# Layer-norm sums of the second norm moved from TensorE to GpSimd, and the two LoRA down-projection terms summed before their matmul

A Trainium2 kernel in raw Bass, reviewed for correctness before it was run.

## The reference

~~~python
import numpy as np
import jax
import jax.numpy as jnp
def _softmax(x, axis=-1):
    return jax.nn.softmax(x, axis=axis)
def _gelu(x):
    return jax.nn.gelu(x, approximate=True)
def _silu(x):
    return jax.nn.silu(x)
def _sigmoid(x):
    return jax.nn.sigmoid(x)
def _layernorm(x, axis=-1, eps=1e-05):
    m = jnp.mean(x, axis=axis, keepdims=True)
    v = jnp.var(x, axis=axis, keepdims=True)
    return (x - m) / jnp.sqrt(v + eps)
def _scatter_add(tgt, idx, src, axis=0):
    return tgt.at[idx].add(src)
def _segment_sum(src, seg, n):
    return jax.ops.segment_sum(src, seg, n)
kernel_name = 'mk_adaln_d1_jaxref_r8_4649f5'
def setup_inputs(seed: int=0):
    np.random.seed(seed)
    _w = jnp.asarray
    def _L0_attn_setup():
        import math
        import jax, jax.numpy as jnp
        import numpy as np
        HIDDEN = 256
        NUM_HEADS = 32
        HEAD_DIM = HIDDEN // NUM_HEADS
        NUM_BLOCKS = 4
        INTER = 2 * HIDDEN
        EPS = 1e-05
        ROPE_THETA = 10000.0
        def _rmsnorm(x, w):
            var = jnp.mean(x * x, axis=-1, keepdims=True)
            return x * jax.lax.rsqrt(var + EPS) * w
        def _rope_cache(seq_len, dim, theta, scale):
            inv_freq = 1.0 / theta ** (jnp.arange(0, dim, 2, dtype=jnp.float32) / dim)
            t = jnp.arange(seq_len, dtype=jnp.float32) / scale
            freqs = jnp.outer(t, inv_freq)
            emb = jnp.concatenate([freqs, freqs], axis=-1)
            return (jnp.cos(emb), jnp.sin(emb))
        def _apply_rope(x, cos, sin):
            d2 = x.shape[-1] // 2
            x1, x2 = (x[..., :d2], x[..., d2:])
            rot = jnp.concatenate([-x2, x1], axis=-1)
            return x * cos[None, None] + rot * sin[None, None]
        key = jax.random.key(seed)
        ks = jax.random.split(key, 6)
        B, S = (2, 256)
        sc = 0.02
        return {'x': jax.random.normal(ks[0], (B, S, HIDDEN), jnp.float32), 'attn_norm_w': jnp.ones((HIDDEN,), jnp.float32), 'ffn_norm_w': jnp.ones((HIDDEN,), jnp.float32), 'w_qkv': jax.random.normal(ks[1], (3 * HIDDEN, HIDDEN), jnp.float32) * sc, 'w_o': jax.random.normal(ks[2], (HIDDEN, HIDDEN), jnp.float32) * sc, 'w_up': jax.random.normal(ks[3], (2 * INTER, HIDDEN), jnp.float32) * sc, 'w_down': jax.random.normal(ks[4], (HIDDEN, INTER), jnp.float32) * sc}
    _L0_attn_in = _L0_attn_setup()
    def _L0_ffn_setup():
        import jax, jax.numpy as jnp
        import numpy as np
        B, S, D = (4, 256, 256)
        DFF = 704
        E, K, R = (8, 2, 16)
        SCALING = 32.0 / 16.0
        key = jax.random.key(seed)
        ks = jax.random.split(key, 12)
        s = lambda k, shape, scale: jax.random.normal(k, shape, dtype=jnp.float32) * scale
        return {'x': s(ks[0], (B, S, D), 1.0), 'Wg': s(ks[1], (DFF, D), 0.02), 'Wu': s(ks[2], (DFF, D), 0.02), 'Wd': s(ks[3], (D, DFF), 0.02), 'Wr': s(ks[4], (E, D), 0.02), 'Ag': s(ks[5], (E, R, D), 0.02), 'Bg': s(ks[6], (E, DFF, R), 0.02), 'Au': s(ks[7], (E, R, D), 0.02), 'Bu': s(ks[8], (E, DFF, R), 0.02), 'Ad': s(ks[9], (E, R, DFF), 0.02), 'Bd': s(ks[10], (E, D, R), 0.02)}
    _L0_ffn_in = _L0_ffn_setup()
    _L0_c = _w((lambda *s: np.random.randn(*s).astype(np.float32) * 0.05)(4, 256))
    _L0_wmod = _w((lambda *s: np.random.randn(*s).astype(np.float32) * 0.05)(256, 6 * 256) * 256 ** (-0.5))
    _d = {'L0_attn_x': _L0_attn_in['x'], 'L0_attn_attn_norm_w': _L0_attn_in['attn_norm_w'], 'L0_attn_ffn_norm_w': _L0_attn_in['ffn_norm_w'], 'L0_attn_w_qkv': _L0_attn_in['w_qkv'], 'L0_attn_w_o': _L0_attn_in['w_o'], 'L0_attn_w_up': _L0_attn_in['w_up'], 'L0_attn_w_down': _L0_attn_in['w_down'], 'L0_ffn_Wg': _L0_ffn_in['Wg'], 'L0_ffn_Wu': _L0_ffn_in['Wu'], 'L0_ffn_Wd': _L0_ffn_in['Wd'], 'L0_ffn_Wr': _L0_ffn_in['Wr'], 'L0_ffn_Ag': _L0_ffn_in['Ag'], 'L0_ffn_Bg': _L0_ffn_in['Bg'], 'L0_ffn_Au': _L0_ffn_in['Au'], 'L0_ffn_Bu': _L0_ffn_in['Bu'], 'L0_ffn_Ad': _L0_ffn_in['Ad'], 'L0_ffn_Bd': _L0_ffn_in['Bd'], 'L0_c': _L0_c, 'L0_wmod': _L0_wmod}
    _x0 = _d['L0_attn_x']
    _d['L0_attn_x'] = jax.random.normal(jax.random.fold_in(jax.random.key(seed), 1), (4, 512, 256), dtype=_x0.dtype)
    del _x0
    return _d
def reference(L0_attn_x, L0_attn_attn_norm_w, L0_attn_ffn_norm_w, L0_attn_w_qkv, L0_attn_w_o, L0_attn_w_up, L0_attn_w_down, L0_ffn_Wg, L0_ffn_Wu, L0_ffn_Wd, L0_ffn_Wr, L0_ffn_Ag, L0_ffn_Bg, L0_ffn_Au, L0_ffn_Bu, L0_ffn_Ad, L0_ffn_Bd, L0_c, L0_wmod):
    def _L0_attn_ref(x, attn_norm_w, ffn_norm_w, w_qkv, w_o, w_up, w_down):
        import math
        import jax, jax.numpy as jnp
        import numpy as np
        HIDDEN = 256
        NUM_HEADS = 32
        HEAD_DIM = HIDDEN // NUM_HEADS
        NUM_BLOCKS = 4
        INTER = 2 * HIDDEN
        EPS = 1e-05
        ROPE_THETA = 10000.0
        def _rmsnorm(x, w):
            var = jnp.mean(x * x, axis=-1, keepdims=True)
            return x * jax.lax.rsqrt(var + EPS) * w
        def _rope_cache(seq_len, dim, theta, scale):
            inv_freq = 1.0 / theta ** (jnp.arange(0, dim, 2, dtype=jnp.float32) / dim)
            t = jnp.arange(seq_len, dtype=jnp.float32) / scale
            freqs = jnp.outer(t, inv_freq)
            emb = jnp.concatenate([freqs, freqs], axis=-1)
            return (jnp.cos(emb), jnp.sin(emb))
        def _apply_rope(x, cos, sin):
            d2 = x.shape[-1] // 2
            x1, x2 = (x[..., :d2], x[..., d2:])
            rot = jnp.concatenate([-x2, x1], axis=-1)
            return x * cos[None, None] + rot * sin[None, None]
        B, S, _ = x.shape
        residual = x
        h = _rmsnorm(x, attn_norm_w)
        qkv = jnp.einsum('bsh,oh->bso', h, w_qkv)
        qkv = qkv.reshape(B, S, 3, NUM_HEADS, HEAD_DIM)
        q, k, v = (qkv[:, :, 0], qkv[:, :, 1], qkv[:, :, 2])
        q = q.transpose(0, 2, 1, 3)
        k = k.transpose(0, 2, 1, 3)
        v = v.transpose(0, 2, 1, 3)
        cos, sin = _rope_cache(S, HEAD_DIM, ROPE_THETA, 1.0)
        q = _apply_rope(q, cos, sin)
        k = _apply_rope(k, cos, sin)
        scale = 1.0 / math.sqrt(HEAD_DIM)
        attn = jnp.einsum('bhqd,bhkd->bhqk', q, k) * scale
        num_blocks = max(1, min(NUM_BLOCKS, S))
        blk = math.ceil(S / num_blocks)
        pos = jnp.arange(S)
        block_ids = pos // blk
        block_mask = block_ids[:, None] != block_ids[None, :]
        causal_mask = pos[:, None] < pos[None, :]
        invalid = causal_mask | block_mask
        mask_floor = jnp.finfo(attn.dtype).min
        attn = jnp.where(invalid[None, None], mask_floor, attn)
        attn = jax.nn.softmax(attn, axis=-1)
        context = jnp.einsum('bhqk,bhkd->bhqd', attn, v)
        context = context.transpose(0, 2, 1, 3).reshape(B, S, HIDDEN)
        x = residual + jnp.einsum('bsh,oh->bso', context, w_o)
        residual = x
        h = _rmsnorm(x, ffn_norm_w)
        up = jnp.einsum('bsh,oh->bso', h, w_up)
        gate, value = (up[..., :INTER], up[..., INTER:])
        down = jnp.einsum('bsi,oi->bso', jax.nn.silu(gate) * value, w_down)
        return residual + down
    def _L0_ffn_ref(x, Wg, Wu, Wd, Wr, Ag, Bg, Au, Bu, Ad, Bd):
        import jax, jax.numpy as jnp
        import numpy as np
        B, S, D = (4, 256, 256)
        DFF = 704
        E, K, R = (8, 2, 16)
        SCALING = 32.0 / 16.0
        b, s, d = x.shape
        xf = x.reshape(-1, d)
        gate_base = xf @ Wg.T
        up_base = xf @ Wu.T
        base_out = jax.nn.silu(gate_base) * up_base @ Wd.T
        router_logits = xf @ Wr.T
        probs = jax.nn.softmax(router_logits.astype(jnp.float32), axis=-1)
        topw, topi = jax.lax.top_k(probs, K)
        topw = topw.astype(x.dtype)
        expert_w = jnp.sum(jax.nn.one_hot(topi, E, dtype=x.dtype) * topw[..., None], axis=1)
        def expert_step(acc, params):
            Ag_e, Bg_e, Au_e, Bu_e, Ad_e, Bd_e, we = params
            g_lora = xf @ Ag_e.T @ Bg_e.T * SCALING
            u_lora = xf @ Au_e.T @ Bu_e.T * SCALING
            h = jax.nn.silu(gate_base + g_lora) * (up_base + u_lora)
            d_delta = h @ Ad_e.T @ Bd_e.T * SCALING
            return (acc + d_delta * we[:, None], None)
        acc0 = jnp.zeros_like(base_out)
        acc, _ = jax.lax.scan(expert_step, acc0, (Ag, Bg, Au, Bu, Ad, Bd, expert_w.T))
        return (base_out + acc).reshape(b, s, d)
    x = L0_attn_x
    mod = (_silu(L0_c) @ L0_wmod).reshape(L0_c.shape[0], 6, 1, -1)
    sa, ca, ga, sb, cb, gb = (mod[:, 0], mod[:, 1], mod[:, 2], mod[:, 3], mod[:, 4], mod[:, 5])
    ga = (2 * (ga >= 0) - 1) * jnp.maximum(jnp.abs(ga), 0.25)
    gb = (2 * (gb >= 0) - 1) * jnp.maximum(jnp.abs(gb), 0.25)
    h = _layernorm(x, axis=-1) * (1 + ca) + sa
    x = x + ga * _L0_attn_ref(h, L0_attn_attn_norm_w, L0_attn_ffn_norm_w, L0_attn_w_qkv, L0_attn_w_o, L0_attn_w_up, L0_attn_w_down)
    h = _layernorm(x, axis=-1) * (1 + cb) + sb
    x = x + gb * _L0_ffn_ref(h, L0_ffn_Wg, L0_ffn_Wu, L0_ffn_Wd, L0_ffn_Wr, L0_ffn_Ag, L0_ffn_Bg, L0_ffn_Au, L0_ffn_Bu, L0_ffn_Ad, L0_ffn_Bd)
    return x
_drawn_inputs = setup_inputs
def setup_inputs(seed=0):
    import zlib
    import numpy as np
    out = dict(_drawn_inputs(seed))
    spreads = {'L0_attn_attn_norm_w': (1.0, 0.6), 'L0_attn_ffn_norm_w': (1.0, 0.6)}
    factors = {'L0_attn_w_qkv': 8.0,
     'L0_attn_w_o': 8.0,
     'L0_attn_w_up': 8.0,
     'L0_attn_w_down': 8.0,
     'L0_ffn_Wg': 7.598,
     'L0_ffn_Wu': 7.061,
     'L0_ffn_Wd': 6.935,
     'L0_ffn_Wr': 8.0,
     'L0_ffn_Ag': 8.0,
     'L0_ffn_Bg': 8.0,
     'L0_ffn_Au': 8.0,
     'L0_ffn_Bu': 8.0,
     'L0_ffn_Ad': 8.0,
     'L0_ffn_Bd': 8.0}
    for name, (base, spread) in spreads.items():
        noise = np.random.default_rng([zlib.crc32(name.encode()), seed]).standard_normal(out[name].shape)
        drawn = base * np.exp(spread * noise) if base else spread * noise
        out[name] = jnp.asarray(drawn.astype(out[name].dtype))
    for name, factor in factors.items():
        out[name] = (out[name] * factor).astype(out[name].dtype)
    return out
~~~

## The kernel before

This version passed the check below.

Parts that the change does not touch are left out, as marked.

~~~python
from contextlib import ExitStack
import numpy as np
import concourse.bass as bass
from concourse import mybir
ALU = mybir.AluOpType
ACT = mybir.ActivationFunctionType
F32 = mybir.dt.float32
F32R = mybir.dt.float32r
BF16 = mybir.dt.bfloat16
AX_X = mybir.AxisListType.X
P = 128
B, S, D = 4, 512, 256
KT = D // P
HEADS, HD = 32, 8
BLOCK = S // 4
INTER = 512
MT = INTER // P
DFF = 704
E, R = 8, 16
EPS = 1e-5
SCALE = float(HD) ** -0.5
LORA_SCALE = 2.0
MASKED = -1e30
GH = 4
HALF = HEADS // 2
GQ = HALF // GH
BLOCKS = S // BLOCK
UNITS = 2 * BLOCKS
PARTS = 3
MROW = PARTS * 32
KS = MROW + GH
FF_TILES = [(m * P, min(P, DFF - m * P)) for m in range(-(-DFF // P))]
FT = len(FF_TILES)
VARIANTS = 3
SPLIT_WIDTHS = [("qk", KT * 2 * D), ("v", KT * D), ("up", KT * 2 * INTER), ("ag", KT * E * R),
                ("au", KT * E * R), ("wg", KT * DFF), ("wu", KT * DFF), ("bg", DFF), ("bu", DFF),
                ("wd", FT * D), ("ad", FT * E * R)]
PLAIN_WIDTHS = [("o", KT * D), ("down", MT * D), ("bd", D), ("r", KT * E)]
CONST_WIDTHS = [("cos", S), ("sin", S), ("ident", P), ("mean", P), ("swap", P), ("head", GH), ("before", E * E), ("one", 1)]
# ... lines 40 to 45 left out
SPLIT, SPLIT_COLS = layout(SPLIT_WIDTHS)
PLAIN, PLAIN_COLS = layout(PLAIN_WIDTHS)
CONST, CONST_COLS = layout(CONST_WIDTHS)
CHUNK_WIDTHS = [KT * 3 * D] + 4 * [4 * S]
CHUNK_WIDTHS += [SPLIT_COLS - sum(CHUNK_WIDTHS)]
CHUNKS = [(sum(CHUNK_WIDTHS[:c]), width) for c, width in enumerate(CHUNK_WIDTHS)]
EARLY_CHUNKS = 3
# ... lines 53 to 57 left out
FF_STEPS = ff_steps()
FF_USED = [VARIANTS * m + v + 1 for m, v in FF_STEPS]
# ... lines 60 to 64 left out
class Norm:
    def __init__(self, signals, std, rstd, where):
        (self.sum_ready, self.mean_ready, self.centred, self.sq_ready, self.square_mean, self.std_ready,
         self.rstd_ready, self.rstd_spread, self.scaled, self.shifted, self.rms_normed, self.n_hi_ready,
         self.n_lo_ready) = signals
        self.std, self.rstd, self.where = std, rstd, where
def adaln_kernel(nc, x, smalls, wmod, wsplit, wplain, consts, masks, out):
    with ExitStack() as ctx:
        def sb(name, shape, dt=F32):
            return ctx.enter_context(nc.sbuf_tensor(name, shape, dt))
        def signal(name, per_row, before=0):
            return Signal(ctx.enter_context(nc.semaphore(name)), per_row, before)
# ... lines 77 to 95 left out
        with nc.sbuf_tensor("tile_f", [P, 16, S], F32) as tile_f:
# ... lines 97 to 106 left out
        bank = ctx.enter_context(nc.psum_tensor("bank", [P, 8, S], F32))
        def hi_lo(name):
            at, width = SPLIT[name]
            return w_hi[:, at:at + width], w_lo[:, at:at + width]
        def plain(name):
            at, width = PLAIN[name]
            return w_plain[:, at:at + width]
        def con(name):
            at, width = CONST[name]
            return const[:, at:at + width]
# ... lines 117 to 199 left out
        down_scaled = signal("down_scaled", KT)
        x2_ready = signal("x2_ready", KT)
        route_ready = signal("route_ready", 1)
        l_copied = signal("l_copied", 1)
        l_steps = signal("l_steps", 10)
        l_exp_done = signal("l_exp_done", 1)
        l_picks = signal("l_picks", 2)
        spread = signal("spread", 4)
        pick_t = signal("pick_t", 4)
        pick_copied = signal("pick_copied", 4)
        lora_a = signal("lora_a", 1)
        lora_in = signal("lora_in", 4)
        lora_hi = signal("lora_hi", 4)
        lora_lo = signal("lora_lo", 4)
        gu_ready = signal("gu_ready", FT * VARIANTS)
        ff_silu = signal("ff_silu", FT * VARIANTS)
        ff_prod = signal("ff_prod", FT * VARIANTS)
        ff_hi = signal("ff_hi", FT * VARIANTS)
        ff_lo = signal("ff_lo", FT * VARIANTS)
        ff_used = signal("ff_used", FT * VARIANTS - 2)
        z_ready = signal("z_ready", 2)
        z_steps = signal("z_steps", 2)
        y_ready = signal("y_ready", 1)
        out_ready = signal("out_ready", 1, before=1)
        stored = signal("stored", 16, before=16)
        fills = [("s1", 0), ("s1", 1), ("t", 0)]
        for u in range(UNITS):
            for a in range(2):
                fills += [("s2", 2 * u + a)] + ([("s1", 2 * u + 2 + a)] if u + 1 < UNITS else [])
            if u + 1 < UNITS:
                fills += [("t", u + 1)]
        slot_of = {fill: n % 3 for n, fill in enumerate(fills)}
        freed_by = {"s1": max_done, "t": max_rows, "s2": exp_done}
        def slot(fill):
            at = (2, 4, 0)[slot_of[fill]]
            return bank[:, at:at + 2, :]
        def up_bank(m, part):
            return (3, 5, 0, 3)[m] + part
        def mod_ps(where):
            return bank[:, where, 0:6 * KT * B].rearrange("p (c b) -> p c b", b=B)
        def diagonal(flat, first):
            step = P + HD
            whole = flat[:, first:first + 7 * step + HD]
            return bass.AP(whole.tensor, whole.offset, [whole.ap[0], [step, 8], [1, HD]])
        def half_stacked(engine, row, half, ahead):
            for i in (2 * half, 2 * half + 1):
                engine.wait_ge(stacked[i].sem, stacked[i].count(row, PARTS * GQ * 16, ahead))
        def stack_tile(engine, row, i, ahead):
            half, is_k = i // 2, i % 2
            engine.wait_ge(rope_hi.sem, rope_hi.count(row, i + 1, ahead))
            engine.wait_ge(rope_lo.sem, rope_lo.count(row, i + 1, ahead))
            if engine is nc.gpsimd:
                nc.gpsimd.tensor_tensor(pool_mark[:], con("one"), con("one"), ALU.mult)
            hi, lo = rope_hl[i]
            dest = k_st if is_k else q_st
            for part, src in enumerate((hi, lo, hi) if is_k else (hi, hi, lo)):
                for gq in range(GQ):
# ... lines 257 to 260 left out
        def _(sp):
# ... lines 262 to 281 left out
            def row_steps(row, last):
                if not last:
                    sp.wait_ge(h_moved.sem, h_moved.count(row, 1))
                    load(h_next[:], row + 1, x_loaded)
                sp.wait_ge(out_ready.sem, out_ready.count(row, 0))
                half_stacked(sp, row, 1, 0)
                load(x_res, row, res_loaded)
                if not last:
                    stack(row, 1)
                sp.wait_ge(out_ready.sem, out_ready.count(row, 1))
                sp.dma_start(out[bass.ds(row, 1)].rearrange("b p t s -> p (b t) s"), out_tiles)\
                    .then_inc(stored.sem, 16)
            stack(0, 0)
            with sp.Fori(0, B - 1) as row:
                row_steps(row, False)
            row_steps(B - 1, True)
            sp.wait_ge(stored.sem, stored.count(B - 1, 16))
        @block.gpsimd
        def _(pool):
            def tile_sums(norm, src):
                nc.gpsimd.tensor_tensor(tile_sum, src[:, 0, :], src[:, 1, :], ALU.add).then_inc(norm.sum_ready.sem, 1)
            def square_sums(row, n, ahead):
                pool.wait_ge(front.sq_ready.sem, front.sq_ready.count(row, n + 1, ahead))
                tile_sums(front, sq)
            def rope_cos(row, i, ahead):
                pool.wait_ge(qk_copied.sem, qk_copied.count(row, i + 1, ahead))
                if i:
                    pool.wait_ge(rope_done.sem, rope_done.count(row, i, ahead))
                nc.gpsimd.tensor_tensor(q_cos, qk_sb[:, i % 2, :], con("cos"), ALU.mult).then_inc(cos_done.sem, 1)
            def spread_keys(row, u, ahead):
                blk, half = u % BLOCKS, u // BLOCKS
                if u in (0, BLOCKS):
                    half_stacked(pool, row, half, ahead)
                if u == 0 and ahead:
                    pool.wait_ge(gu_ready.sem, gu_ready.count(row, FT * VARIANTS))
                if u >= 2:
                    pool.wait_ge(s2_ready.sem, s2_ready.count(row, 2 * (u - 1)))
                src = k_st[0:KS, half * GQ:(half + 1) * GQ, blk * P:(blk + 1) * P].bitcast(F32)
                nc.gpsimd.tensor_tensor(k_ex[u % 2][0:KS, :, 0, :], src,
                                        con("head")[0:KS, 0:1].unsqueeze(2).broadcast_to([KS, GQ, P]), ALU.mult)
                for hh in range(1, GH):
                    last = nc.gpsimd.tensor_scalar(k_ex[u % 2][0:KS, :, hh, :], src,
                                                   con("head")[0:KS, hh:hh + 1], 1.0, ALU.mult, ALU.mult)
                last.then_inc(k_spread.sem, 1)
            def spread_values(row, u, ahead):
                blk, half = u % BLOCKS, u // BLOCKS
                if u in (0, 2):
                    pool.wait_ge(v_copied.sem, v_copied.count(row, u // 2 + 1, ahead))
                if u:
                    pool.wait_ge(pv_done.sem, pv_done.count(row, 2 * u))
                elif ahead:
                    pool.wait_ge(pv_done.sem, pv_done.count(row, 2 * UNITS))
                values = v_sb[:, blk, half * P:(half + 1) * P].rearrange("p (a j d) -> p a j d", a=2, d=HD)
                for a in range(2):
                    flat = v_ex[:, 8 * a:8 * a + 8, :].rearrange("p j c -> p (j c)")
                    last = nc.gpsimd.tensor_tensor(diagonal(flat, 0), values[:, a],
                                                   con("one").unsqueeze(2).broadcast_to([P, 8, HD]), ALU.mult)
                last.then_inc(v_spread.sem, 1)
            def first_units(row, ahead):
                pool.wait_ge(rope_lo.sem, rope_lo.count(row, 4, ahead))
                for u in range(2):
                    spread_keys(row, u, ahead)
                spread_values(row, 0, ahead)
            def row_steps(row, last):
                for u in range(UNITS):
                    if 2 <= u + 1 < UNITS:
                        spread_keys(row, u + 1, 0)
                    if u:
                        spread_values(row, u, 0)
                    if u == 1 and not last:
                        pool.wait_ge(x_loaded.sem, x_loaded.count(row, 16, 1))
                        pool.wait_ge(out_ready.sem, out_ready.count(row, 0))
                        tile_sums(front, h_next)
                    if u in (4, 7) and not last:
                        square_sums(row, 0 if u == 4 else 1, 1)
                if not last:
                    for i in range(4):
                        rope_cos(row, i, 1)
                    stack_tile(nc.gpsimd, row, 3, 1)
                    first_units(row, 1)
            pool.wait_ge(x_loaded.sem, 16)
            tile_sums(front, h_next)
            pool.wait_ge(front.sum_ready.sem, 1)
            nc.gpsimd.memset(k_st[MROW:P, :, :].bitcast(F32), 1.0).then_inc(ones_set.sem, 1)
            pool.wait_ge(ones_set.sem, 1)
            nc.gpsimd.memset(v_ex[:], 0.0).then_inc(ones_set.sem, 1)
            pool.wait_ge(ones_set.sem, 2)
            for a in range(2):
                flat = v_ex[:, 8 * a:8 * a + 8, :].rearrange("p j c -> p (j c)")
                nc.gpsimd.memset(diagonal(flat, P // 2), 1.0).then_inc(ones_set.sem, 1)
            for n in range(2):
                square_sums(0, n, 0)
            pool.wait_ge(chunk_lo.sem, EARLY_CHUNKS)
            for i in range(4):
                rope_cos(0, i, 0)
            stack_tile(nc.gpsimd, 0, 3, 0)
            pool.wait_ge(ones_set.sem, 4)
            pool.wait_ge(chunk_lo.sem, len(CHUNKS))
            first_units(0, 0)
            with pool.Fori(0, B - 1) as row:
                row_steps(row, False)
            row_steps(B - 1, True)
        @block.scalar
        def _(act):
            act.wait_ge(small_loaded.sem, 16)
            nc.scalar.activation(act_c[:], small[:, 2 * KT:], ACT.Silu).then_inc(cond_ready.sem, 1)
            def chunk_highs(chunks):
# ... lines 389 to 392 left out
            def squares(norm, n, src):
                for t in range(KT):
                    last = nc.scalar.activation(sq[:, t, :], src[:, t, :], ACT.Square)
                last.then_inc(norm.sq_ready.sem, 1)
            def deviation(norm, row, n, ahead):
                act.wait_ge(norm.square_mean.sem, norm.square_mean.count(row, n + 1, ahead))
                nc.scalar.activation(norm.std[:], bank[:, norm.where, 0:S // P], ACT.Sqrt, bias=eps_col[:])\
                    .then_inc(norm.std_ready.sem, 1)
            def shift(norm, row, ahead, to, src, columns):
# ... lines 402 to 421 left out
            def copy_v(row, i, ahead):
                act.wait_ge(v_proj.sem, v_proj.count(row, i + 1, ahead))
                nc.scalar.copy(arena[:, 4 + i, :], bank[:, 7 if i == 0 else 1, :]).then_inc(v_copied.sem, 1)
            def rms_highs(norm, row, ahead):
                for t in range(KT):
# ... lines 427 to 431 left out
            def front_projections(row, ahead):
# ... lines 433 to 446 left out
                if ahead:
                    act.wait_ge(x2_ready.sem, x2_ready.count(row, KT))
                copy_v(row, 0, ahead)
                if ahead:
# ... lines 451 to 461 left out
            def row_steps(row, last):
# ... lines 463 to 491 left out
                act.wait_ge(rest.rstd_spread.sem, rest.rstd_spread.count(row, 1))
                nc.scalar.copy(mlp_rstd, bank[:, rest.where, :]).then_inc(mlp_rstd_ready.sem, 1)
                for m in range(MT):
                    act.wait_ge(gate_ready.sem, gate_ready.count(row, m + 1))
                    if m >= 2:
                        act.wait_ge(hidden_done.sem, hidden_done.count(row, m - 1))
                    nc.scalar.activation(silu_out[m % 2], gate_scaled[m % 2], ACT.Silu).then_inc(up_silu.sem, 1)
                if last:
                    nc.scalar.preload_act_table(ACT.Sqrt)
# ... lines 501 to 565 left out
        def _(dve):
# ... lines 567 to 569 left out
            def front_columns():
# ... lines 571 to 574 left out
                part = mod_all[:, KT:2 * KT, :]
                nc.vector.tensor_scalar(part, part, 1.0, None, ALU.add).then_inc(mod_steps.sem, 1)
                dve.wait_ge(mod_steps.sem, 2)
            def other_columns():
# ... lines 579 to 582 left out
                part = mod_all[:, 4 * KT:5 * KT, :]
                nc.vector.tensor_scalar(part, part, 1.0, None, ALU.add).then_inc(mod_steps.sem, 1)
                for n, c in enumerate((2, 5)):
                    part = mod_all[:, c * KT:(c + 1) * KT, :]
# ... lines 587 to 592 left out
                    dve.wait_ge(mod_steps.sem, 7 + 4 * n)
                    nc.vector.scalar_tensor_tensor(part, sign, -1.0, part, ALU.add, ALU.mult).then_inc(mod_steps.sem, 1)
                dve.wait_ge(mod_steps.sem, 12)
            def chunk_lows(chunks):
# ... lines 597 to 601 left out
            def centre(norm, row, ahead, to, src):
                dve.wait_ge(norm.mean_ready.sem, norm.mean_ready.count(row, 1, ahead))
                for t in range(KT):
                    last = nc.vector.tensor_tensor(to[:, t, :], src[:, t, :], bank[:, norm.where, :], ALU.subtract)
# ... lines 606 to 609 left out
            def scale(norm, row, n, ahead, to, src, columns, done):
                dve.wait_ge(norm.rstd_spread.sem, norm.rstd_spread.count(row, n + 1, ahead))
                for t in range(KT):
                    nc.vector.scalar_tensor_tensor(to[:, t, :], src[:, t, :], columns[:, t:t + 1],
                                                   bank[:, norm.where, :], ALU.mult, ALU.mult).then_inc(done.sem, 1)
            def n_lows(norm, row, n, ahead):
                for t in range(KT):
# ... lines 617 to 665 left out
            def unit_max(row, u, ahead):
                if u:
                    dve.wait_ge(max_t.sem, max_t.count(row, u))
                for a in range(2):
                    n = 2 * u + a
                    dve.wait_ge(s1_ready.sem, s1_ready.count(row, n + 1, ahead))
                    nc.vector.tensor_reduce(neg_max[:, 2 * a:2 * a + 2, MROW:KS],
                                            slot(("s1", n)).rearrange("p a (h s) -> p a h s", s=P),
                                            AX_X, ALU.max, negate=True).then_inc(max_done.sem, 1)
            def row_steps(row, is_last):
                dve.wait_ge(out_ready.sem, out_ready.count(row, 0))
# ... lines 677 to 710 left out
                for t in range(KT):
                    dve.wait_ge(o_proj.sem, o_proj.count(row, t + 1))
                    nc.vector.tensor_tensor(h[:, t, :], h[:, t, :], bank[:, t, :], ALU.add).then_inc(x1_ready.sem, 1)
                for t in range(KT):
                    dve.wait_ge(x1_ready.sem, x1_ready.count(row, t + 1))
# ... lines 716 to 741 left out
                for t in range(KT):
                    nc.vector.scalar_tensor_tensor(x_res[:, t, :], h[:, t, :], mod[:, 2 * KT + t:2 * KT + t + 1],
                                                   x_res[:, t, :], ALU.mult, ALU.add).then_inc(residual_ready.sem, 1)
                for t in range(KT):
                    dve.wait_ge(residual_ready.sem, residual_ready.count(row, t + 1))
# ... lines 747 to 749 left out
                    dve.wait_ge(down_scaled.sem, down_scaled.count(row, t + 1))
                    nc.vector.tensor_tensor(h[:, t, :], h[:, t, :], x_res[:, t, :], ALU.add).then_inc(x2_ready.sem, 1)
                if is_last:
                    centre(rest, row, 0, xc, h)
# ... lines 754 to 818 left out
                def ff_product(n):
# ... lines 820 to 822 left out
                    if n >= 2:
                        dve.wait_ge(ff_lo.sem, ff_lo.count(row, n - 1))
                    else:
                        dve.wait_ge(pick_t.sem, pick_t.count(row, n + 1))
                    nc.vector.tensor_tensor(pair_tmp[n % 2][0:width], silu_out[n % 2][0:width],
                                            bank[0:width, 3 + 2 * (m % 2), :], ALU.mult).then_inc(ff_prod.sem, 1)
                dve.wait_ge(lora_a.sem, lora_a.count(row, 1))
                ff_product(0)
                for kind in range(2):
                    if kind and not is_last:
                        half_stacked(dve, row, 0, 1)
                    lora_input(2 * kind)
# ... lines 835 to 837 left out
                    if kind == 0:
                        ff_low(0)
                ff_product(1)
                for n in range(2, len(FF_STEPS)):
                    if 2 < n < len(FF_STEPS) - 1:
                        ff_low(n - 2)
                    if n == len(FF_STEPS) - 2:
                        ff_low(n - 1)
                    ff_product(n)
                ff_low(len(FF_STEPS) - 2)
                ff_low(len(FF_STEPS) - 1)
                for k in range(2):
                    dve.wait_ge(z_ready.sem, z_ready.count(row, k + 1))
                    nc.vector.tensor_tensor(silu_out[k], picks_t[2 + k], bank[:, k, :], ALU.mult)\
                        .then_inc(z_steps.sem, 1)
                if not is_last:
                    dve.wait_ge(z_steps.sem, z_steps.count(row, 2))
                    unit_max(row, 0, 1)
                dve.wait_ge(y_ready.sem, y_ready.count(row, 1))
                for t in range(KT):
                    last = nc.vector.scalar_tensor_tensor(pair_tmp[t], bank[:, 6 + t, :],
                                                          mod[:, 5 * KT + t:5 * KT + t + 1], h[:, t, :],
                                                          ALU.mult, ALU.add)
                last.then_inc(out_ready.sem, 1)
            centre(front, 0, 0, h_next, h_next)
            inverse(front, 0, 0, 0)
            chunk_lows(range(EARLY_CHUNKS))
            front_columns()
            front_modulation(0, 0)
            front_scale(0, 0)
            inverse(front, 0, 1, 0)
            front_rms(0, 0)
            front_rope(0, 0)
            other_columns()
            chunk_lows(range(EARLY_CHUNKS, len(CHUNKS)))
            dve.wait_ge(chunk_lo.sem, len(CHUNKS))
            unit_max(0, 0, 0)
            with dve.Fori(0, B - 1) as row:
                row_steps(row, False)
            row_steps(B - 1, True)
        @block.tensor
        def _(pe):
            def product(to, w, w_cols, acts, rows, start, stop):
                (wh, wl), (ah, al) = w, acts
                nc.tensor.matmul(to, wl[rows, w_cols], ah[rows], start=start, stop=False)
                nc.tensor.matmul(to, wh[rows, w_cols], al[rows], start=False, stop=False)
                return nc.tensor.matmul(to, wh[rows, w_cols], ah[rows], start=False, stop=stop)
            def normed(w, width, cols, to, tile_ready=None):
                for kt in range(KT):
                    if tile_ready is not None:
                        tile_ready(kt)
                    last = product(to, w, slice(kt * width + cols.start, kt * width + cols.stop),
                                   (n_hi[:, kt, :], n_lo[:, kt, :]), slice(0, P), kt == 0, kt == KT - 1)
                return last
            def mean(norm, row, ahead):
                pe.wait_ge(norm.sum_ready.sem, norm.sum_ready.count(row, 1, ahead))
                nc.tensor.matmul(bank[:, norm.where, :], con("mean"), tile_sum, start=True, stop=True)\
                    .then_inc(norm.mean_ready.sem, 1)
            def second_mean(row):
                for t in range(KT):
                    pe.wait_ge(x2_ready.sem, x2_ready.count(row, t + 1))
                    last = nc.tensor.matmul(bank[:, rest.where, :], con("mean"), h[:, t, :], start=t == 0,
                                            stop=t == KT - 1)
                last.then_inc(rest.mean_ready.sem, 1)
            def mean_squares(norm, row, n, ahead):
                if norm is front:
                    pe.wait_ge(norm.sum_ready.sem, norm.sum_ready.count(row, n + 2, ahead))
                    tiles = [tile_sum]
                else:
                    pe.wait_ge(norm.sq_ready.sem, norm.sq_ready.count(row, n + 1, ahead))
                    tiles = [sq[:, t, :] for t in range(KT)]
                for j in range(S // P):
                    for t, tile in enumerate(tiles):
                        last = nc.tensor.matmul(bank[:, norm.where, j:j + 1], tile[:, j * P:(j + 1) * P],
                                                con("mean")[:, 0:1], start=t == 0, stop=t == len(tiles) - 1)
                last.then_inc(norm.square_mean.sem, 1)
            def spread_rstd(norm, row, n, ahead):
                pe.wait_ge(norm.rstd_ready.sem, norm.rstd_ready.count(row, n + 1, ahead))
                for j in range(S // P):
                    last = nc.tensor.matmul(bank[:, norm.where, j * P:(j + 1) * P],
                                            norm.rstd[:, j:j + 1].broadcast_to([P, P]), con("ident"),
                                            start=True, stop=True)
                last.then_inc(norm.rstd_spread.sem, 1)
            def swap(row, i, ahead):
                pe.wait_ge(qk_copied.sem, qk_copied.count(row, i + 1, ahead))
                if i >= 2:
                    pe.wait_ge(sin_done.sem, sin_done.count(row, i - 1, ahead))
                nc.tensor.matmul(bank[:, 5 + i % 2, :], con("swap"), qk_sb[:, i % 2, :], start=True, stop=True)\
                    .then_inc(swapped.sem, 1)
            def project_qk(row, i, ahead, tile_ready=None):
                first = (i // 2) * P + (i % 2) * D
                if i >= 2:
# ... lines 930 to 932 left out
            def project_v(i):
                wv = hi_lo("v")
                for blk in (2 * i, 2 * i + 1):
                    to = bank[:, 7 if i == 0 else 1, (blk % 2) * D:(blk % 2 + 1) * D]
                    for kt in range(KT):
                        rows = slice(kt * S + blk * P, kt * S + (blk + 1) * P)
                        feats = slice(kt * D, (kt + 1) * D)
                        nh = n_hi[:].rearrange("p t s -> p (t s)")[:, rows]
                        nl = n_lo[:].rearrange("p t s -> p (t s)")[:, rows]
                        nc.tensor.matmul(to, nl, wv[0][:, feats], start=kt == 0, stop=False)
                        nc.tensor.matmul(to, nh, wv[1][:, feats], start=False, stop=False)
                        last = nc.tensor.matmul(to, nh, wv[0][:, feats], start=False, stop=kt == KT - 1)
                last.then_inc(v_proj.sem, 1)
            def front_projections(row, ahead):
                def tile_ready(kt):
                    pe.wait_ge(front.n_lo_ready.sem, front.n_lo_ready.count(row, kt + 1, ahead))
                project_qk(row, 0, ahead, tile_ready)
                if ahead:
                    second_mean(row)
                project_qk(row, 1, ahead)
                swap(row, 0, ahead)
                project_qk(row, 2, ahead)
                swap(row, 1, ahead)
                if ahead:
                    mean_squares(rest, row, 1, 0)
                project_qk(row, 3, ahead)
                swap(row, 2, ahead)
                if ahead:
                    spread_rstd(rest, row, 1, 0)
                project_v(0)
                swap(row, 3, ahead)
                project_v(1)
            def fill(row, kind, n):
                at = fills.index((kind, n))
                if at >= 3:
# ... lines 968 to 970 left out
            def masked(to, which):
                nc.tensor.matmul(to, mask[:, 0, :], mask[:, which:which + 1, :].broadcast_to([P, GH, P]),
                                 start=True, stop=which == 2)
            def scores_for_max(row, n, ahead):
                u, a = n // 2, n % 2
# ... lines 976 to 989 left out
            def row_steps(row, is_last):
# ... lines 991 to 1043 left out
                for kt in range(KT):
                    pe.wait_ge(ctx_done.sem, ctx_done.count(row, (kt + 1) * BLOCKS))
                    for t in range(KT):
                        last = nc.tensor.matmul(bank[:, t, :], plain("o")[:, kt * D + t * P:kt * D + (t + 1) * P],
                                                ctx_n[:, kt, :], start=kt == 0, stop=kt == KT - 1)
                        if kt == KT - 1:
# ... lines 1050 to 1052 left out
                for m in range(MT):
# ... lines 1054 to 1057 left out
                    for part in range(2):
                        last = normed(hi_lo("up"), 2 * INTER, slice(part * INTER + m * P, part * INTER + (m + 1) * P),
                                      bank[:, up_bank(m, part), :], mlp_input if m == part == 0 else None)
                        if m == 1 and part == 0:
                            spread_rstd(rest, row, 0, 0)
                    last.then_inc(up_ready.sem, 1)
                    if m == 0:
                        mean_squares(rest, row, 0, 0)
                if not is_last:
                    spread_rstd(front, row, 1, 1)
                pe.wait_ge(hidden_done.sem, hidden_done.count(row, 3))
                pe.wait_ge(x1_ready.sem, x1_ready.count(row, KT))
                for t in range(KT):
                    for m in range(MT):
                        if t == 0:
                            pe.wait_ge(hidden_done.sem, hidden_done.count(row, m + 1))
                        last = nc.tensor.matmul(bank[:, t, :], plain("down")[:, m * D + t * P:m * D + (t + 1) * P],
                                                hidden[:, m, :], start=m == 0, stop=m == MT - 1)
                    last.then_inc(down_ready.sem, 1)
                if is_last:
                    second_mean(row)
                    mean_squares(rest, row, 1, 0)
                    spread_rstd(rest, row, 1, 0)
                else:
                    front_projections(row, 1)
                pe.wait_ge(rest.shifted.sem, rest.shifted.count(row, 1))
                for j in range(S // P):
                    for kt in range(KT):
                        last = nc.tensor.matmul(bank[:, 3, j * E:(j + 1) * E], xc[:, kt, j * P:(j + 1) * P],
                                                plain("r")[:, kt * E:(kt + 1) * E], start=kt == 0, stop=kt == KT - 1)
                last.then_inc(route_ready.sem, 1)
                def ffn_input(kt):
                    pe.wait_ge(rest.n_lo_ready.sem, rest.n_lo_ready.count(row, KT + kt + 1))
                normed(hi_lo("ag"), E * R, slice(0, E * R), bank[:, 0, :], ffn_input)
                if not is_last:
                    pe.wait_ge(v_copied.sem, v_copied.count(row, 2, 1))
                    pe.wait_ge(sin_done.sem, sin_done.count(row, 4, 1))
                normed(hi_lo("au"), E * R, slice(0, E * R), bank[:, 1, :]).then_inc(lora_a.sem, 1)
                gate_banks = [(2, 3), (4, 5)]
                def base(m):
                    at, width = FF_TILES[m]
                    if m >= 2:
                        pe.wait_ge(ff_prod.sem, ff_prod.count(row, FF_STEPS.index((m - 2, 2)) + 1))
                    for name, where in zip(("wg", "wu"), gate_banks[m % 2]):
                        last = normed(hi_lo(name), DFF, slice(at, at + width), bank[0:width, where, :])
                    last.then_inc(gu_ready.sem, 1)
                def transposed_picks(kinds):
                    for kind in kinds:
# ... lines 1106 to 1108 left out
                        for j in range(S // P):
                            last = nc.tensor.transpose(bank[:, 6 + kind % 2, j * P:(j + 1) * P],
                                                       spread_t[kind][:, j * P:(j + 1) * P], con("ident"))
                        last.then_inc(pick_t.sem, 1)
# ... lines 1113 to 1132 left out
                def down(m, v):
# ... lines 1134 to 1136 left out
                    if v == 0:
                        for t in range(KT):
                            last = product(bank[:, 6 + t, :], hi_lo("wd"), slice(m * D + t * P, m * D + (t + 1) * P),
                                           ff_hl[n % 4], rows, m == 0, m == FT - 1)
                    else:
                        last = product(bank[:, v - 1, :], hi_lo("ad"), slice(m * P, (m + 1) * P),
                                       ff_hl[n % 4], rows, m == 0, m == FT - 1)
# ... lines 1144 to 1154 left out
                    down(m - 1, 1)
                    base(m + 1)
                    down(m - 1, 2)
                    lora(m, 2)
                    down(m, 0)
                lora(FT - 1, 1)
                down(FT - 2, 1)
                down(FT - 2, 2)
                lora(FT - 1, 2)
                down(FT - 1, 0)
                down(FT - 1, 1)
                down(FT - 1, 2)
                if not is_last:
                    scores_for_max(row, 0, 1)
                    scores_for_max(row, 1, 1)
                for k in range(2):
                    pe.wait_ge(z_steps.sem, z_steps.count(row, k + 1))
                    for t in range(KT):
                        last = nc.tensor.matmul(bank[:, 6 + t, :], plain("bd")[:, t * P:(t + 1) * P], silu_out[k],
                                                start=False, stop=k == 1, skip_group_check=True)
                last.then_inc(y_ready.sem, 1)
            def modulate(columns, where):
                for c in columns:
                    for kt in range(KT):
                        last = nc.tensor.matmul(mod_ps(where)[:, c, :],
                                                wm[:, kt * 6 * D + c * P:kt * 6 * D + (c + 1) * P],
                                                act_c[:, kt * B:(kt + 1) * B], start=kt == 0, stop=kt == KT - 1)
                last.then_inc(mod_ready.sem, 1)
            pe.wait_ge(const_loaded.sem, 16)
            mean(front, 0, 0)
            mean_squares(front, 0, 0, 0)
            pe.wait_ge(cond_ready.sem, 1)
            pe.wait_ge(wmod_loaded.sem, 16)
            modulate(range(2 * KT), 0)
            spread_rstd(front, 0, 0, 0)
# ... lines 1190 to 1200 left out
            pe.wait_ge(plain_loaded.sem, 16)
            pe.wait_ge(chunk_lo.sem, len(CHUNKS))
            with pe.Fori(0, B - 1) as row:
                row_steps(row, False)
            row_steps(B - 1, True)
def _tiles(w):
    n_out, n_in = w.shape
# ... lines 1208 to 1214 left out
def _constants():
# ... lines 1216 to 1229 left out
    before = np.tile((np.arange(E)[None, :] < np.arange(E)[:, None]).reshape(1, -1), (P, 1))
    parts = {"cos": np.tile(np.cos(angle), (P // HD, 1)), "sin": np.tile(np.sin(angle) * sign, (P // HD, 1)),
# ... lines 1232 to 1234 left out
def kernel(**inputs):
# ... lines 1236 to 1263 left out
    args = [nc.dram_tensor(f"in_{k}", v.shape, mybir.dt.from_np(v.dtype), kind="ExternalInput").ap()
            for k, v in arrays.items()]
    out = nc.dram_tensor("out_0", (B, P, KT, S), F32, kind="ExternalOutput").ap()
# ... lines 1267 to 1271 left out
~~~

## The change

The change takes work off TensorE. The second norm (`rest`) now follows the scheme of the first. GpSimd adds the two feature tiles into `tile_sum`, and TensorE runs one matmul per mean or mean of squares instead of one per tile, so `second_mean` disappears. In the FFN, VectorE adds the two gated LoRA terms `silu_out[0]` and `silu_out[1]`, so the `bd` projection runs once per output tile. `project_qk(row, 1, ahead)` moves ahead of the second norm's mean so that TensorE has work while GpSimd forms the sum.

~~~diff
--- before.py
+++ after.py
@@ -217,9 +217,9 @@
         ff_hi = signal("ff_hi", FT * VARIANTS)
         ff_lo = signal("ff_lo", FT * VARIANTS)
         ff_used = signal("ff_used", FT * VARIANTS - 2)
         z_ready = signal("z_ready", 2)
-        z_steps = signal("z_steps", 2)
+        z_steps = signal("z_steps", 3)
         y_ready = signal("y_ready", 1)
         out_ready = signal("out_ready", 1, before=1)
         stored = signal("stored", 16, before=16)
         fills = [("s1", 0), ("s1", 1), ("t", 0)]
@@ -299,11 +299,11 @@
         @block.gpsimd
         def _(pool):
             def tile_sums(norm, src):
                 nc.gpsimd.tensor_tensor(tile_sum, src[:, 0, :], src[:, 1, :], ALU.add).then_inc(norm.sum_ready.sem, 1)
-            def square_sums(row, n, ahead):
-                pool.wait_ge(front.sq_ready.sem, front.sq_ready.count(row, n + 1, ahead))
-                tile_sums(front, sq)
+            def square_sums(norm, row, n, ahead):
+                pool.wait_ge(norm.sq_ready.sem, norm.sq_ready.count(row, n + 1, ahead))
+                tile_sums(norm, sq)
             def rope_cos(row, i, ahead):
                 pool.wait_ge(qk_copied.sem, qk_copied.count(row, i + 1, ahead))
                 if i:
                     pool.wait_ge(rope_done.sem, rope_done.count(row, i, ahead))
@@ -352,11 +352,17 @@
                         pool.wait_ge(x_loaded.sem, x_loaded.count(row, 16, 1))
                         pool.wait_ge(out_ready.sem, out_ready.count(row, 0))
                         tile_sums(front, h_next)
                     if u in (4, 7) and not last:
-                        square_sums(row, 0 if u == 4 else 1, 1)
+                        square_sums(front, row, 0 if u == 4 else 1, 1)
+                square_sums(rest, row, 0, 0)
+                pool.wait_ge(x2_ready.sem, x2_ready.count(row, KT))
+                tile_sums(rest, h)
                 if not last:
-                    for i in range(4):
+                    rope_cos(row, 0, 1)
+                square_sums(rest, row, 1, 0)
+                if not last:
+                    for i in range(1, 4):
                         rope_cos(row, i, 1)
                     stack_tile(nc.gpsimd, row, 3, 1)
                     first_units(row, 1)
             pool.wait_ge(x_loaded.sem, 16)
@@ -369,9 +375,9 @@
             for a in range(2):
                 flat = v_ex[:, 8 * a:8 * a + 8, :].rearrange("p j c -> p (j c)")
                 nc.gpsimd.memset(diagonal(flat, P // 2), 1.0).then_inc(ones_set.sem, 1)
             for n in range(2):
-                square_sums(0, n, 0)
+                square_sums(front, 0, n, 0)
             pool.wait_ge(chunk_lo.sem, EARLY_CHUNKS)
             for i in range(4):
                 rope_cos(0, i, 0)
             stack_tile(nc.gpsimd, 0, 3, 0)
@@ -849,8 +855,10 @@
                 for k in range(2):
                     dve.wait_ge(z_ready.sem, z_ready.count(row, k + 1))
                     nc.vector.tensor_tensor(silu_out[k], picks_t[2 + k], bank[:, k, :], ALU.mult)\
                         .then_inc(z_steps.sem, 1)
+                dve.wait_ge(z_steps.sem, z_steps.count(row, 2))
+                nc.vector.tensor_tensor(silu_out[0], silu_out[0], silu_out[1], ALU.add).then_inc(z_steps.sem, 1)
                 if not is_last:
                     dve.wait_ge(z_steps.sem, z_steps.count(row, 2))
                     unit_max(row, 0, 1)
                 dve.wait_ge(y_ready.sem, y_ready.count(row, 1))
@@ -889,28 +897,17 @@
                     last = product(to, w, slice(kt * width + cols.start, kt * width + cols.stop),
                                    (n_hi[:, kt, :], n_lo[:, kt, :]), slice(0, P), kt == 0, kt == KT - 1)
                 return last
             def mean(norm, row, ahead):
-                pe.wait_ge(norm.sum_ready.sem, norm.sum_ready.count(row, 1, ahead))
+                pe.wait_ge(norm.sum_ready.sem, norm.sum_ready.count(row, 1 if norm is front else 2, ahead))
                 nc.tensor.matmul(bank[:, norm.where, :], con("mean"), tile_sum, start=True, stop=True)\
                     .then_inc(norm.mean_ready.sem, 1)
-            def second_mean(row):
-                for t in range(KT):
-                    pe.wait_ge(x2_ready.sem, x2_ready.count(row, t + 1))
-                    last = nc.tensor.matmul(bank[:, rest.where, :], con("mean"), h[:, t, :], start=t == 0,
-                                            stop=t == KT - 1)
-                last.then_inc(rest.mean_ready.sem, 1)
             def mean_squares(norm, row, n, ahead):
-                if norm is front:
-                    pe.wait_ge(norm.sum_ready.sem, norm.sum_ready.count(row, n + 2, ahead))
-                    tiles = [tile_sum]
-                else:
-                    pe.wait_ge(norm.sq_ready.sem, norm.sq_ready.count(row, n + 1, ahead))
-                    tiles = [sq[:, t, :] for t in range(KT)]
+                sums = n + 2 if norm is front or n == 1 else 1
+                pe.wait_ge(norm.sum_ready.sem, norm.sum_ready.count(row, sums, ahead))
                 for j in range(S // P):
-                    for t, tile in enumerate(tiles):
-                        last = nc.tensor.matmul(bank[:, norm.where, j:j + 1], tile[:, j * P:(j + 1) * P],
-                                                con("mean")[:, 0:1], start=t == 0, stop=t == len(tiles) - 1)
+                    last = nc.tensor.matmul(bank[:, norm.where, j:j + 1], tile_sum[:, j * P:(j + 1) * P],
+                                            con("mean")[:, 0:1], start=True, stop=True)
                 last.then_inc(norm.square_mean.sem, 1)
             def spread_rstd(norm, row, n, ahead):
                 pe.wait_ge(norm.rstd_ready.sem, norm.rstd_ready.count(row, n + 1, ahead))
                 for j in range(S // P):
@@ -946,11 +943,11 @@
             def front_projections(row, ahead):
                 def tile_ready(kt):
                     pe.wait_ge(front.n_lo_ready.sem, front.n_lo_ready.count(row, kt + 1, ahead))
                 project_qk(row, 0, ahead, tile_ready)
+                project_qk(row, 1, ahead)
                 if ahead:
-                    second_mean(row)
-                project_qk(row, 1, ahead)
+                    mean(rest, row, 0)
                 swap(row, 0, ahead)
                 project_qk(row, 2, ahead)
                 swap(row, 1, ahead)
                 if ahead:
@@ -1074,9 +1071,9 @@
                         last = nc.tensor.matmul(bank[:, t, :], plain("down")[:, m * D + t * P:m * D + (t + 1) * P],
                                                 hidden[:, m, :], start=m == 0, stop=m == MT - 1)
                     last.then_inc(down_ready.sem, 1)
                 if is_last:
-                    second_mean(row)
+                    mean(rest, row, 0)
                     mean_squares(rest, row, 1, 0)
                     spread_rstd(rest, row, 1, 0)
                 else:
                     front_projections(row, 1)
@@ -1166,13 +1163,12 @@
                 down(FT - 1, 2)
                 if not is_last:
                     scores_for_max(row, 0, 1)
                     scores_for_max(row, 1, 1)
-                for k in range(2):
-                    pe.wait_ge(z_steps.sem, z_steps.count(row, k + 1))
-                    for t in range(KT):
-                        last = nc.tensor.matmul(bank[:, 6 + t, :], plain("bd")[:, t * P:(t + 1) * P], silu_out[k],
-                                                start=False, stop=k == 1, skip_group_check=True)
+                pe.wait_ge(z_steps.sem, z_steps.count(row, 3))
+                for t in range(KT):
+                    last = nc.tensor.matmul(bank[:, 6 + t, :], plain("bd")[:, t * P:(t + 1) * P], silu_out[0],
+                                            start=False, stop=True, skip_group_check=True)
                 last.then_inc(y_ready.sem, 1)
             def modulate(columns, where):
                 for c in columns:
                     for kt in range(KT):
~~~

## The check

The check is the build for the chip, then a run in the instruction-level simulator with its race detector on. The run must end, and the outputs must be finite and agree with the reference within bounds. The ways it can end:

A. it passes
B. a data race: two accesses to the same memory (SBUF, PSUM or DRAM) that nothing orders, a PSUM bank conflict among them
C. a semaphore race: a wait that different increments can meet, or an increment or clear that is not ordered with a wait and can change what the wait sees
D. deadlock or hang: instructions wait on each other for ever, whether the build finds the cycle, the simulator stops, or the run times out
E. NaN or inf turns up in an output or on the way
F. wrong values: finite, but they differ from the reference by more than the check allows
G. a read of memory that was never written or still holds another tile's data, or an access out of bounds
H. the build refuses the kernel: no space, an operand or instruction that the hardware rules do not allow, or a check of the builder such as low-precision accumulation
I. the chip stops the program with an error

## The review, before the run

**`rest.sum_ready` counts.** Each row GpSimd increments it for squares 0, then `tile_sums(rest, h)`, then squares 1. The waits are 1 for `mean_squares(rest, row, 0, 0)`, 2 for `mean(rest, row, 0)` and 3 for `mean_squares(rest, row, 1, 0)`. The last row runs the same three. The front keeps 1, 2, 3. This needs 3 per row in the declaration, which is not shown. The front already needs 3 and both norms use one 13-signal `Norm`, so a shared 3 is likely.

**`tile_sum` reuse**, one buffer now serving both norms:
- Front squares 1 → rest squares 0. The old kernel already needed the GpSimd read of `sq` ordered before ACT overwrote it with the rest squares. The visible path is `front.sum_ready` 3 → PE `mean_squares(front, …)` → ACT, directly or through `o_proj` and `x1_ready`. That path also covers PE's read of `tile_sum`.
- Rest squares 0 → sum of `h`. GpSimd waits `x2_ready.count(row, KT)`. That follows `down_ready`, which follows `mean_squares(rest, row, 0, 0)` in PE order.
- Sum of `h` → rest squares 1. `sq_ready` 2 follows `centre`, which follows `mean_ready`.
- Rest squares 1 → next row's `tile_sums(front, h_next)`. That waits on `out_ready`, after `y_ready`.

**What `tile_sum` may alias.** It looks like a view into shared storage. MLP temporaries are written after `mlp_rstd`, so after `mean_squares(rest, 0)`, and are consumed before `x2_ready`; sharing with them is harmless. FFN buffers are written after routing. The prelude waits `chunk_lo` before `rope_cos` but not before `tile_sums`, which suggests `q_cos` and `tile_sum` are different slots. A rope high or low tile in the same slot cannot be excluded.

**`sq` and `h`.** GpSimd finishes reading `sq` before `sum_ready`. ACT rewrites it only after PE's `square_mean` reaches `deviation`. `h` is next overwritten after `out_ready`, with the GpSimd read behind PE's mean.

**Deadlock around the projections.** GpSimd now runs `rope_cos(0)`, `square_sums(rest, row, 1, 0)`, `rope_cos(1)`.
- Reusing `qk_sb[:, 0]` for tile 2 needs, of `cos_done`, only 1, which comes before the new wait.
- Reusing `qk_sb[:, 1]` for tile 3 needs `cos_done` 2, after the new wait. Old PE order already put `mean_squares(rest, row, 1, 0)` before `project_qk(3)`, so ACT must square before it copies tile 3.
- A cycle would form if VectorE ran rope tile 1 before `centre(rest, …)`, or if ACT ran front squares 1 after rest squares 0. Both are hidden, and both are unlikely given where PE asks for the mean.

**`project_qk(row, 1, ahead)` moved earlier.** It used to sit behind PE's `x2_ready` wait in `second_mean`. Its bank must therefore not be 0 or 1, where VectorE may still be reading `down`. Tile 0 already ran without that wait. Banks 3 and 4 are free once `hidden_done` 4 is met, and `swap` uses 5 and 6. The same holds for the earlier copy into `qk_sb[:, 1]`.

**`z_steps`.** There are 3 per row and PE waits 3. The add waits 2 before reading both terms, so the same-engine read-after-write is covered. `unit_max` still waits 2. Old PE reads of `silu_out` were already unordered against its writes to `neg_max`, so the two cannot overlap. `silu_out[1]` is next rewritten after `y_ready`, which follows step 3.

**Numerics and PSUM.** Both old matmuls used the same `plain("bd")` columns, so `bd·z0 + bd·z1 = bd·(z0 + z1)`. The single `start=False, stop=True` adds to the sum in bank `6 + t`; the PSUM page of the Trainium skill says such a matmul adds where the written bit is set, and it is. Each mean column is now one complete `start=True, stop=True` matmul with the same `mean` constant. GpSimd touches only SBUF. Shapes and dtypes match existing calls.

The place that deserves the least trust is the longer life of `tile_sum` through the next row's front projections, followed by the moved `project_qk(row, 1, ahead)`.

Chances: A 0.70, B 0.13, C 0.02, D 0.08, E 0.01, F 0.03, G 0.01, H 0.02, I 0.00.

Forecast: A

## The result

The version passed the check.

## Which parts matter

Each of these was run through the same check:

- the change without its part at lines 853 to 912 (from `if not is_last:`) of the kernel before: failed with a data race ("RaceCondition: Single-core race (core 0) / WRITE(arena) without proper synchronization with prior op READ(arena) which is PE instruction #507, but this WRITE is only synchronized with PE instructions through #494. / Prior Instruction I-2787 :  PE Matmult wait:S[rest_sq_ready]>=R[PE_tmp_2784] out=[dt.float32@bank_set+1024:[[4096, 128], [1, 1]]] in=[dt.float32@const_set+1152:[[1477, 128], [1, 1]], dt.float32@arena_set+1024:[[5120, 128], [1, 128]]] start_tensor_calc=True stop_tensor_calc=False tile_size=(128, 128) tile_position=(0, 0) ")

## Why

**One sum buffer, each PE read tied to one sum.** Per row, `rest.sum_ready` rises for squares 0, for `tile_sums(rest, h)` and for squares 1. PE waits 1, then `1 if norm is front else 2` for the mean, then 3 through `sums = n + 2 if norm is front or n == 1 else 1`.

Three rewrites of `tile_sum` come after PE has read the previous sum, partly by way of ACT and VectorE code that is omitted; another, the first rest sum over the front's last sum, rests on ACT code that is omitted too:
- The sum of `h` waits `x2_ready.count(row, KT)`. The down projection behind `x2_ready` comes after `mean_squares(rest, row, 0, 0)` in PE order.
- The sum of squares 1 waits `sq_ready` 2. The second set of squares needs `centre`, which waits `mean_ready`.
- The next row's `tile_sums(front, h_next)` waits `out_ready`, which follows `y_ready`.

**The run that decides.** Lines 853 to 912 cover the VectorE add, the new wait in `mean`, and the rewrite of `mean_squares`. Without them GpSimd still forms the rest sums, but PE reads the `sq` tiles on `rest_sq_ready`. The check then reports a write to `arena` unordered with such a PE read.

The message can be placed. `const_set+1152` is `con("mean")` counted in elements (512 + 512 + 128). So `bank_set+1024` with rows of 4096 is column 0 of bank 2, and `arena_set+1024` is the start of arena slot 2. With `start=True`, `stop=False`, this is `j == 0`, `t == 0`.

The wait value is held in a register, so the matmul is in the `Fori` body. If each matmul takes one number and nothing in the omitted lines between takes one, the twelve `up` matmuls for `m == 0` are #495 to #506. Then #494 is the last output-projection matmul and #507 is the first of `mean_squares(rest, row, 0, 0)`.

A writer that waited on `sq_ready`, by way of `x1_ready` and `o_proj`, would be ordered only through #494. GpSimd's `square_sums(rest, row, 0, 0)` fits exactly, and it is the new writer in that stretch. That would mean `tile_sum` shares storage with the first `sq` tile, so the add is done in place. The message does not name the writer, and the allocation of `tile_sum` is among the omitted lines, so this is inference.

In the full change the hazard is gone. PE no longer reads the separate squares on `sq_ready`; it waits `sum_ready` and reads `tile_sum` after GpSimd's write.

**Slips nearby, not run alone.** With `mean(rest, …)` waiting for 1, the squares' increment would already satisfy it, and PE could read while GpSimd writes the sum of `h`. With PE waiting for 2 on `z_steps`, it could read `silu_out[0]` during the in-place add. A PE wait of 3 without the add would leave `z_steps` short. The run with the part left out has this fault and the `mean` wait of 1 as well, but the race it reports is on the `sq` read, so it proves nothing about either.

**The LoRA merge.** VectorE waits `z_steps.count(row, 2)` before the add, and PE waits 3 before `bd`. Both old products used the same `bd` columns, so summing first is algebraically equal. The pass shows the rounding stays within bounds.

**Moved work.** `rope_cos(row, 0, 1)` precedes `square_sums(rest, row, 1, 0)`, and `project_qk(row, 1, ahead)` precedes the mean. The full run ends without a race or hang. No run isolates either move, so their margin is not shown.

## On a chip

The simulator pass does not show whether the change is faster on a chip: the three added two-input GpSimd sums per row read SBUF and can block, or be blocked by, VectorE instructions with two SBUF inputs. This rests on the SBUF page of the Trainium skill and on `tile_sums` in the code. No chip run is shown.

## The review in hindsight

The forecast of A was right. The deciding step was matching the waits 1, 2 and 3 on `rest.sum_ready` to the three GpSimd sums, then finding a wait that holds each rewrite of `tile_sum` until PE has read the last sum.

One gap: the list under "What `tile_sum` may alias" names MLP temporaries, FFN buffers and rope tiles, but not `sq`. The run with the part left out suggests that overlap. Its order was still covered by the stated paths, because in the full change PE reads `tile_sum` for these sums, not the separate squares, and the review's paths hold the later writes behind that read.

The place given least trust, the next row's front projections, was not where the shown failure arose. That failure is best placed at the first rest squares, where PE must switch from `sq` to `tile_sum` together with the GpSimd sum.

## What to carry to other kernels

When a reduction moves to another engine, move the consumer's wait and its operand in the same change. Otherwise a reader left on the raw tiles and the new summing engine can wait on the same signal; if the sum is written into storage that the raw tiles share, nothing orders that write with the read. The run with the part left out failed with a race on such a reader. When one sum buffer serves several sums per row, pair each count with one writer and find the wait that holds each rewrite behind the last read.
